# A change to a kernel

A Trainium2 kernel in raw Bass. Each change is traced through the code before it is run; then its result is given, and at the end why.

## The inputs

From the reference program:

~~~python
kernel_name = 'mk_gnn_preln_d4_gnn_r8_c96fd2'
~~~

The reference program's inputs, by name, type and shape:

~~~text
x: float32 [12500, 96]
src: int32 [200000]
dst: int32 [200000]
edge_attr_96: float32 [200000, 96]
L0_gnn_W0: float32 [2, 96, 96]
L0_gnn_b0: float32 [2, 96]
L0_gnn_W1: float32 [2, 96, 96]
L0_gnn_b1: float32 [2, 96]
L0_gnn_W2: float32 [2, 192, 96]
L0_gnn_b2: float32 [2, 96]
L1_gnn_W: float32 [96, 96]
L1_gnn_b: float32 [96]
L2_gnn_W1: float32 [96, 96]
L2_gnn_b1: float32 [96]
L2_gnn_W2: float32 [96, 96]
L2_gnn_b2: float32 [96]
L2_gnn_W3: float32 [96, 96]
L2_gnn_b3: float32 [96]
L3_gnn_Wm1: float32 [192, 96]
L3_gnn_bm1: float32 [96]
L3_gnn_Wm2: float32 [96, 96]
L3_gnn_bm2: float32 [96]
L3_gnn_Wu1: float32 [192, 96]
L3_gnn_bu1: float32 [96]
L3_gnn_Wu2: float32 [96, 96]
L3_gnn_bu2: float32 [96]
~~~

## The kernel

This version passes the check below. Parts that the changes do not touch are left out, as marked.

~~~python
from contextlib import ExitStack
import concourse.bass as bass
from concourse import mybir
F32 = mybir.dt.float32
I32 = mybir.dt.int32
I16 = mybir.dt.int16
F16 = mybir.dt.float16
BF16 = mybir.dt.bfloat16
FP8 = mybir.dt.float8e4
U8 = mybir.dt.uint8
ALU = mybir.AluOpType
ACT = mybir.ActivationFunctionType
AX = mybir.AxisListType.X
N, D = 12500, 96
E = 200000
NT = 98
NPAD = NT * 128
P = 128
TPG = 8
GE = P * TPG
# ... lines 21 to 27 left out
WIN = 128
# ... lines 29 to 34 left out
PASS_BLOCKS = (58, 56, 58, 58, 58, 56)
# ... lines 36 to 39 left out
BLOCKS_BEFORE = [sum(PASS_BLOCKS[:a]) for a in range(7)]
GROUPS_BEFORE = [sum(PASS_GROUPS[:a]) for a in range(7)]
LEAST, LEAST_DG = min(PASS_BLOCKS), min(PASS_DG)
FIRST_BANK = [sum(b - 1 for b in PASS_BLOCKS[:a]) % 2 for a in range(6)]
LAST_BANK = [(FIRST_BANK[a] + PASS_BLOCKS[a] - 1) % 2 for a in range(6)]
DT = DG * TPG
TURNS, SLOTS, SIDE = 11, 8, 5
TURNS_SLOTS = TURNS * SLOTS
AC = 7
ACW = NT // AC * WIN
# ... lines 50 to 56 stand in the diff
def tables_landed(a, d, m):
    extra = sum(b in EARLY_PASSES for b in range(1, a)) if m < 4 else 0
    own = a in EARLY_PASSES and (d > 1 and m < 4 or d == 1 and m == 3)
    return 16 * (sum(PASS_BLOCKS[1:a]) + extra + d + 1 + own)
FAR = -1.0e6
# ... lines 62 to 67 left out
MW = NT * WN
# ... lines 69 to 87 left out
PIECES_FIRST = 10
# ... lines 89 to 100 left out
PW, PQ = 3 * D + 2, 3 * D
TURN_AT = 3
HALVES, UNITS = 2, 2 * TURNS
# ... lines 104 to 107 left out
def unit_slots(a):
    slots, free = {}, 0
    for u in range(TURNS - 1):
        done = (PASS_HEADS[a] + SIDE * (u + 1)) * AC + TURN_AT + 1
        first = max(free, next(t for t in range(TURNS * SLOTS) if pieces_before(a, t + 1) >= done))
# ... lines 113 to 117 left out
def units_in(a, t):
    return [(half, u, t - UNIT_SLOTS[a][half, u]) for u in range(TURNS - 1) for half in range(HALVES)
            if 0 <= t - UNIT_SLOTS[a][half, u] < 4]
PHASES = ("in", "l0a", "l0b", "l1", "l2a", "l2b", "l2c")
PRODUCT_AFTER = {"l0b": 4, "l1": 1, "l2a": 1, "l2b": 1, "l2c": 1}
PER = {"uns": (0, 1, 1, 0, 0, 0, 0), "ags": (0, 1, 1, 1, 1, 1, 1), "hts": (0, 1, 1, 0, 0, 0, 0), "out": (0, 1, 1, 1, 1, 1, 1),
# ... lines 124 to 128 left out
def build(nc, t, out):
    ctx = ExitStack()
    with ctx:
# ... lines 132 to 137 left out
        tables = [dram(f"table{k}", (P, NT * D)) for k in range(2)]
# ... lines 139 to 141 left out
        xres = dram("xres", (P, NT * D))
# ... lines 143 to 150 left out
        PARTS = sb("PARTS", [P, NT * PW], BF16)
# ... lines 152 to 173 left out
        AB = [work[:, 2048 + k * ACW // 4:2048 + (k + 1) * ACW // 4].bitcast(U8) for k in range(AC)]
# ... lines 175 to 258 left out
        w_m1 = wt(8, D, 2)
# ... lines 260 to 264 left out
        PS = ctx.enter_context(nc.psum_tensor("PS", [P, 8, 512], F32))
# ... lines 266 to 275 left out
        S = {name: sem(f"n_{name}") for name in PER}
        R = {name: sem(f"r_{name}") for name in PER if PER[name][1]}
# ... lines 278 to 280 left out
        n_last, r_last = sem("n_last"), sem("r_last")
        n_xlast = sem("n_xlast")
        n_beside = sem("n_beside")
        p_ld = [sem(f"p_ld{m}") for m in range(AC)]
# ... lines 285 to 313 left out
        d_ld = {m: sem(f"d_ld{m}") for m in LOADED}
        d_mm = sem("d_mm")
        d_cp = sem("d_cp")
        d_turn = sem("d_turn")
        d_add = sem("d_add")
# ... lines 319 to 323 left out
        TURN_B, PRE_B, OUT_B = (4, 3), ((5, 6), (2, 3)), (1, 7)
# ... lines 325 to 327 left out
        def dense_bank(a, d):
            return 2 + (FIRST_BANK[a] + d) % 2
# ... lines 330 to 335 left out
        def at(s, name, phase):
            return 0 if s is R else UNITS * sum(PER[name][:phase])
        def prev(s, name, phase, v):
            return v * PER[name][phase] + (at(s, name, phase) + 1)
        def this(s, name, phase, v, n=0):
            return v * PER[name][phase] + (at(s, name, phase) + n + 2)
# ... lines 342 to 347 left out
        def tiles(half, u):
            if half == 0:
                return u * 5, 5, u * 2
            return u * 4 + SPLIT, 3 if isinstance(u, int) and u == TURNS - 1 else 4, u * 2 + 1
# ... lines 352 to 364 left out
        def u3(ap, n):
            return ap[:, 0:n * D].rearrange("p (j f) -> p j f", f=D)
# ... lines 367 to 374 left out
        def before(s, name, phase, half, u):
            return prev(s, name, phase, 0 if apart(phase, half, u) else tiles(half, u)[2])
        def before16(s, name, phase, half, u):
            return prev16(s, name, phase, 0 if apart(phase, half, u) else tiles(half, u)[2])
        def buffers(phase, half, u):
            if apart(phase, half, u):
                return XC_2, SQ_2, H_2, HTS_2, NPT_2, XL_2, SQ_2, AGS_2, st[4:8]
            return XC, SQ, H, HTS, NPT, XL, SQ, AGS[phase > 1], st[0:4]
        def banks(phase, half, u):
            return (5, 3 - LAST_BANK[phase - 1]) if apart(phase, half, u) else (6, 4)
        def halves_bank(phase, half, u):
            return 2 if apart(phase, half, u) else 4
        def halves_of(phase, half, u, m):
            n, bank = tiles(half, u)[1], halves_bank(phase, half, u)
            both = PS[:, bank:bank + -(-n // 2), :].rearrange("p b c -> p (b c)")[:, 0:n * 256]
            return both.rearrange("p (j c) -> p j c", c=256)[:, :, m * D:(m + 1) * D]
        def prod_of(bank, n):
            return PS[:, bank, 0:n * D].rearrange("p (j f) -> p j f", f=D)
        def turned_at(banks_of, j):
            return PS[0:D, banks_of[1], j * P:(j + 1) * P] if j < 4 else PS[0:D, banks_of[0], 0:P]
        def parts_of(phase, half, u):
            t0, n, _ = tiles(half, u)
            rows = (PARTS[:, bass.ds(t0 * PW, n * PW)].rearrange("p (j q) -> p j q", q=PW) if phase == 0 else
                    buffers(phase, half, u)[4][:, 0:n * PQ].rearrange("p (j q) -> p j q", q=PQ))
# ... lines 399 to 407 left out
        def _(sp):
# ... lines 409 to 413 left out
            first = (GROUPS - 1) * GE
# ... lines 415 to 465 left out
            def load_pieces(a, d, m, n, landed=None):
                sp.wait_ge(d_mm, d * AC + (BLOCKS_BEFORE[a] * AC + m + n))
                sp.nop(nofuse=True)
                sp.dma_start(AB_BYTES[:, m * ACW:(m + n) * ACW],
                             amat_rows[bass.ds(block_row(a, d) * P, P), m * ACW:(m + n) * ACW]
                             ).then_inc(d_ld[m] if landed is None else landed, 16)
# ... lines 472 to 474 left out
            def load_parts(a, pieces):
                for m in pieces:
                    w = NT // AC * PQ
                    sp.dma_start(PARTS[:, m * w:(m + 1) * w], newparts[a % 2][:, m * w:(m + 1) * w]).then_inc(p_ld[m], 16)
            def load_part_tiles(a, t0, t1, landed):
                sp.dma_start(PARTS[:, t0 * PQ:t1 * PQ], newparts[a % 2][:, t0 * PQ:t1 * PQ]).then_inc(landed, 16)
            def late_parts(a):
# ... lines 482 to 487 left out
                for m in EARLY:
                    sp.wait_ge(p_ld[m], parts_landed(a, m, False))
# ... lines 490 to 492 left out
            def new_parts(a):
                with sp.If(fast > 0):
# ... lines 495 to 497 left out
                    for m in range(AC):
                        sp.wait_ge(d_mm, BLOCKS_BEFORE[a] * AC + m + 1)
# ... lines 500 to 517 left out
            for v in range(UNITS):
                t0, n, _ = tiles(v % 2, v // 2)
                sp.wait_ge(S["lo"], this(S, "lo", 0, v))
# ... lines 521 to 530 left out
            with sp.If(fast > 0):
                sp.wait_ge(f_acc, 2 + GG)
                sp.wait_ge(d_add, 1 + DB)
# ... lines 534 to 541 left out
            for a in range(1, 6):
                if a > 1:
                    new_parts(a)
                with sp.If(fast > 0):
                    first = 2 if a in EARLY_PASSES else 1
# ... lines 547 to 555 left out
            def table_window(g, k, reused=True):
# ... lines 557 to 559 left out
                sp.dma_start(QW[:, k, :], qtable[bass.ds(base, WIN), :]).then_inc(e_q[k], 16)
# ... lines 561 to 650 left out
        def _(pool):
# ... lines 652 to 764 left out
        def _(act):
            def load_in(v):
                t0, n, _ = tiles(v % 2, v // 2)
# ... lines 768 to 770 left out
                act.dma_start(u3(XIN[v % 4], whole_tiles), rows_dram(t["x"], t0, whole_tiles)).then_inc(n_in[v % 4], 16)
# ... lines 772 to 784 left out
            act.sem_inc(S["ev"], 1)
# ... lines 786 to 791 left out
            def copy_turned_parts(s, phase, half, u):
                t0, n, v = tiles(half, u)
                hts, at_banks = buffers(phase, half, u)[3], banks(phase, half, u)
                act.wait_ge(s["uns"], this(s, "uns", phase, v))
# ... lines 796 to 800 left out
                last.then_inc(s["hts"], 1)
# ... lines 802 to 807 left out
            def clear(s, phase, half, u):
                t0, n, v = tiles(half, u)
                if PHASES[phase] in ("l0a", "l0b", "l2c"):
                    act.wait_ge(s["ags"], this(s, "ags", phase, v))
# ... lines 812 to 814 left out
            def square(s, phase, half, u, part=0):
                _, n, v = tiles(half, u)
# ... lines 817 to 819 left out
            def root(s, phase, half, u, part=0):
                _, n, v = tiles(half, u)
# ... lines 822 to 826 left out
            def store_rows(s, phase, half, u):
                t0, n, v = tiles(half, u)
                h, xl = (buffers(phase, half, u)[k] for k in (2, 5))
                if PHASES[phase] == "l2c":
                    act.wait_ge(s["pqc"], this(s, "pqc", phase, v))
                else:
                    act.wait_ge(s["h"], this(s, "h", phase, v))
                act.dma_start(tables[phase % 2][:, bass.ds(t0 * D, n * D)], h[:, 0:n * D]).then_inc(s["tab"], 16)
                if PHASES[phase] in ("l0b", "l1", "l2c"):
                    act.dma_start(xres[:, bass.ds(t0 * D, n * D)], xl[:, 0:n * D]).then_inc(s["res"], 16)
            def first_part(s, phase, half, u):
                t0, n, v = tiles(half, u)
                whole = buffers(phase, half, u)[6 if PHASES[phase] == "l2c" else 2]
                if PHASES[phase] == "l2c":
                    act.wait_ge(s["pqc"], this(s, "pqc", phase, v))
                    act.wait_ge(s["par"], prev16(s, "par", phase, 0))
                    act.wait_ge(s["q"], before16(s, "q", phase, half, u))
                else:
                    act.wait_ge(s["h"], this(s, "h", phase, v))
# ... lines 846 to 848 left out
                act.activation(parts_of(phase, half, u)[0], u3(whole, n), ACT.Copy).then_inc(s["hi"], 1)
            def second_part(s, phase, half, u):
                t0, n, v = tiles(half, u)
                left = buffers(phase, half, u)[1] if phase else RIN
                act.wait_ge(s["r1"], this(s, "r1", phase, v))
                act.nop(nofuse=True)
                act.activation(parts_of(phase, half, u)[1], u3(left, n), ACT.Copy).then_inc(s["mid"], 1)
            def store_parts(s, phase, half, u):
                t0, n, v = tiles(half, u)
                act.wait_ge(s["mid"], this(s, "mid", phase, v))
                act.wait_ge(s["lo"], this(s, "lo", phase, v))
# ... lines 860 to 866 left out
            def evict(phase, half, u):
                t0, n, v = tiles(half, u)
                hts, at_banks = buffers(phase, half, u)[3], banks(phase, half, u)
                act.wait_ge(S["tr"], this(S, "tr", phase, v))
                act.nop(nofuse=True)
                if PHASES[phase] == "l2c":
                    act.wait_ge(S["pq"], before(S, "pq", phase, half, u))
# ... lines 874 to 882 left out
                last.then_inc(S["ev"], 1)
                if PHASES[phase] == "l2c":
                    act.wait_ge(S["ev"], this(S, "ev", phase, v))
                    act.dma_start(hturned[:, bass.ds(t0 * P, n * P)], hts[0:D, 0:n * P]).then_inc(S["ht"], 16)
            def load_x(phase, half, u, first=False):
                t0, n, v = tiles(half, u)
                xl = buffers(phase, half, u)[5]
                if not first:
                    act.wait_ge(S["h"], before(S, "h", phase, half, u))
                    act.wait_ge(S["res"], before16(S, "res", phase, half, u))
                act.nop(nofuse=True)
                loaded = n_xlast if apart(phase, half, u) else S["xl"]
                if PHASES[phase] != "l0b":
                    act.dma_start(xl[:, 0:n * D], xres[:, bass.ds(t0 * D, n * D)]).then_inc(loaded, 16)
# ... lines 897 to 899 left out
                act.dma_start(u3(xl, n - cut), rows_dram(src, t0, n - cut)).then_inc(loaded, 16)
# ... lines 901 to 912 left out
            def step(s, phase, q, half, u, begun=False):
                name = PHASES[phase]
                if name in ("l0a", "l0b") and q == 0:
                    copy_turned_parts(s, phase, half, u)
                if q == 0:
                    stage(s, phase, half, u)
                    clear(s, phase, half, u)
                if name in ("l0a", "l0b", "l1", "l2c") and q == 1:
                    square(s, phase, half, u)
                    root(s, phase, half, u)
                if name == "l0b" and q == 2:
                    square(s, phase, half, u, 1)
                    root(s, phase, half, u, 1)
                if name != "l2c" and q == (2 if name == "l0b" else 1):
                    store_rows(s, phase, half, u)
                    first_part(s, phase, half, u)
                if name != "l2c" and q == (3 if name == "l0b" else 2):
                    second_part(s, phase, half, u)
                if name in ("l1", "l2a", "l2b") and q == 2 or name == "l2c" and q == 1:
                    evict(phase, half, u)
                if name != "l2c" and q == (2 if name == "l0a" else 3):
                    store_parts(s, phase, half, u)
                if name == "l2c" and q == 3:
                    if not begun:
                        rows_and_first(s, phase, half, u)
                    second_part(s, phase, half, u)
# ... lines 939 to 950 stand in the diff
                for half in range(HALVES):
                    clear(s, phase, half, u)
                for part in range(PER["xc"][phase]):
                    for half in range(HALVES):
                        square(s, phase, half, u, part)
                    for half in range(HALVES):
                        root(s, phase, half, u, part)
                if name == "l2c":
# ... lines 959 to 965 stand in the diff
                        second_part(s, phase, half, u)
                    for half in range(HALVES):
                        store_parts(s, phase, half, u)
                    return
                if inside:
                    act.wait_ge(n_beside, 16 * phase)
                    act.sem_inc(s["par"], 16)
                for half in range(HALVES):
                    first_part(s, phase, half, u)
                for half in range(HALVES):
                    second_part(s, phase, half, u)
                for half in range(HALVES):
                    store_parts(s, phase, half, u)
                for half in range(HALVES):
                    store_rows(s, phase, half, u)
                for half in range(HALVES):
                    if name in ("l1", "l2a", "l2b"):
                        evict(phase, half, u)
# ... lines 984 to 1002 left out
            def place_quad(q):
# ... lines 1004 to 1008 left out
                if q % QUADS == 0 and b >= 2:
                    act.wait_ge(d_mm, AC * b)
# ... lines 1011 to 1019 left out
            def first_pass():
                at_r = {0: (0, stage_clear), 1: (0, copy_turned_parts), 4: (0, square), 6: (0, root),
                        8: (0, rows_and_first), 10: (0, second_part), 12: (0, store_parts)}
                for q in range(DB * QUADS):
# ... lines 1024 to 1027 left out
                    for half, r0 in enumerate((6, 22)):
                        if r == r0 and half == 0:
                            act.wait_ge(d_add, 1 + HEAD + SIDE * i)
                        if r == r0 and half == 1:
                            act.wait_ge(f_acc, 2 + SLOTS * i + UNIT_AT - SKIP)
# ... lines 1033 to 1036 left out
                act.wait_ge(d_add, 1 + DB)
# ... lines 1038 to 1045 left out
            def nodes(s, phase):
                with act.Fori(0, TURNS - 1) as u:
                    for half in range(HALVES):
                        unit(s, phase, half, u)
                last_x(phase)
                last_units(s, phase)
            def beside(a):
                if a == 1:
                    degrees()
                for t in range(TURNS * SLOTS):
                    units = units_in(a, t)
                    if PHASES[a + 1] == "l2c":
# ... lines 1058 to 1064 stand in the diff
                            act.wait_ge(f_acc, GROUPS_BEFORE[a] + SLOTS * (u + 1) + UNIT_AT - PASS_SKIP[a] + 2)
                        step(S, a + 1, q, half, u, begun=True)
                if PHASES[a + 1] == "l0b":
                    for half in range(HALVES):
# ... lines 1069 to 1075 stand in the diff
            def index(g, k, when, used, done, first=0):
                act.wait_ge(used, when)
                act.nop(nofuse=True)
                act.activation(IDX[:, k, :], SRC[:, bass.ds(g * TPG + first * TPG, TPG)], ACT.Copy).then_inc(done, 1)
            def indices(a):
# ... lines 1081 to 1116 left out
            def extras(a):
                with act.If(n_extra > 0):
# ... lines 1119 to 1122 left out
                    with act.Fori(0, EXTRA) as j:
# ... lines 1124 to 1126 left out
                        act.activation(IDX[:, 0, :], SRC[:, bass.ds(g * TPG, TPG)], ACT.Copy).then_inc(x_idx, 1)
# ... lines 1128 to 1140 left out
            with act.If(fast == 0):
# ... lines 1142 to 1145 left out
                act.wait_ge(S["tab"], 16 * done(S, "tab", 1))
                act.wait_ge(S["par"], 16 * done(S, "par", 1))
                nodes(R, 1)
                act.wait_ge(R["tab"], 16 * done(R, "tab", 1))
                act.wait_ge(R["par"], 16 * done(R, "par", 1))
            for a in range(1, 6):
# ... lines 1152 to 1158 left out
                with act.Else():
# ... lines 1160 to 1164 left out
                    for m in range(AC):
                        act.wait_ge(p_ld[m], 16 * a)
# ... lines 1167 to 1182 left out
        def _(dve):
# ... lines 1184 to 1186 left out
            dve.sem_inc(S["pqc"], 1)
# ... lines 1188 to 1327 left out
            def then(s, phase, v, n, ins):
                n[0] += 1
                if phase and isinstance(v, int) and v == UNITS - 1:
                    own, first = (r_last, 0) if s is R else (n_last, sum(PER["chain"][1:phase]))
                    ins.then_inc(own, 1)
                    dve.wait_ge(own, first + n[0])
                    return
                first = 0 if s is R else at(s, "chain", phase) - sum(PER["chain"][1:phase])
                ins.then_inc(s["chain"], 1)
                dve.wait_ge(s["chain"], v * PER["chain"][phase] + (first + n[0]))
            def centred(s, phase, half, u, n, src):
                _, size, v = tiles(half, u)
# ... lines 1340 to 1342 left out
                dve.tensor_tensor(xc, src, per_node(mean, size), ALU.add).then_inc(s["xc"], 1)
            def variance(s, phase, half, u, part=0):
                _, size, v = tiles(half, u)
                sq, cols = buffers(phase, half, u)[1], buffers(phase, half, u)[8]
                dve.wait_ge(s["sq"], stat(s, "sq", phase, half, u, part))
                dve.reduce_sum(cols[1][:, 0:size], u3(sq, size), AX).then_inc(s["var"], 1)
            def inverse(s, phase, half, u, n, part=0):
                _, size, v = tiles(half, u)
# ... lines 1351 to 1353 left out
            def h_free(s, phase, half, u):
                dve.wait_ge(s["tab"], before16(s, "tab", phase, half, u))
# ... lines 1356 to 1358 left out
                if phase > 2:
                    dve.wait_ge(S["tr"], before(S, "tr", phase, half, u))
            def residual(phase, half, u):
# ... lines 1362 to 1364 left out
                else:
                    dve.wait_ge(S["xl"], tiles(half, u)[2] * 16 + 16 * (at(S, "xl", phase) - ahead + 2))
            def begin(s, phase, half, u, n, part=0):
                name = PHASES[phase]
                t0, size, v = tiles(half, u)
# ... lines 1370 to 1372 left out
                if part == 0:
                    dve.wait_ge(s["out"], this(s, "out", phase, v))
# ... lines 1375 to 1380 left out
                    dve.wait_ge(s["read"], this(s, "read", phase, v))
# ... lines 1382 to 1390 left out
            def finish(s, phase, half, u, n, part=0):
                name = PHASES[phase]
                t0, size, v = tiles(half, u)
# ... lines 1394 to 1399 left out
                if name == "l0a":
                    h_free(s, phase, half, u)
                    dve.tensor_tensor(rows, prod, per_node(inv, size), ALU.mult).then_inc(s["h"], 1)
                    dve.wait_ge(s["h"], this(s, "h", phase, v))
                    dve.sem_inc(s["read"], 1)
                    return
                if name == "l0b" and part == 0:
                    dve.tensor_tensor(xc, prod, per_node(inv, size), ALU.mult).then_inc(s["read"], 1)
                    dve.wait_ge(s["read"], this(s, "read", phase, v))
# ... lines 1409 to 1420 left out
            def chain(s, phase, half, u, part=0):
# ... lines 1422 to 1426 left out
            def rest(s, phase, half, u):
                t0, size, v = tiles(half, u)
                bufs = buffers(phase, half, u)
                dve.wait_ge(s["hi"], this(s, "hi", phase, v))
                dve.tensor_tensor(u3(bufs[1] if phase else RIN, size), u3(bufs[6 if PHASES[phase] == "l2c" else 2], size),
                                  parts_of(phase, half, u)[0], ALU.subtract).then_inc(s["r1"], 1)
            def third_part(s, phase, half, u):
                t0, size, v = tiles(half, u)
                parts = parts_of(phase, half, u)
                left = buffers(phase, half, u)[1] if phase else RIN
                dve.wait_ge(s["mid"], this(s, "mid", phase, v))
                dve.tensor_tensor(parts[2], u3(left, size), parts[1], ALU.subtract).then_inc(s["lo"], 1)
            def halves(half, u):
                t0, size, v = tiles(half, u)
                bufs = buffers(6, half, u)
                dve.wait_ge(S["pq"], this(S, "pq", 6, v))
# ... lines 1443 to 1448 stand in the diff
                for part in range(max(1, PER["xc"][phase])):
                    for half in range(HALVES):
                        begin(s, phase, half, u, n[half], part)
                    for half in range(HALVES):
                        if PER["xc"][phase]:
                            variance(s, phase, half, u, part)
                    for half in range(HALVES):
# ... lines 1456 to 1462 stand in the diff
                    third_part(s, phase, half, u)
            def step(s, phase, q, after, half, u):
                name = PHASES[phase]
                if name == "l0b":
                    if after and q in (1, 2):
                        chain(s, phase, half, u, q - 1)
                elif q == 1 and after == (name != "l2c"):
                    chain(s, phase, half, u)
                if name == "l2c":
                    if q == 3 and not after:
                        halves(half, u)
                    if q == 3 and after:
                        rest(s, phase, half, u)
                        third_part(s, phase, half, u)
                    return
                if not after:
                    return
                if q == (3 if name == "l0b" else 2):
                    rest(s, phase, half, u)
                if q == (2 if name == "l0a" else 3):
                    third_part(s, phase, half, u)
# ... lines 1484 to 1514 left out
            def node_in():
                after = {1: first_rows, 2: starts, 4: lists, 5: lists_out, 6: rows_of_t2, 7: weights, 9: guards}
                consts()
                for v in range(UNITS):
# ... lines 1519 to 1521 left out
                    t0, size, _ = tiles(half, u)
# ... lines 1523 to 1595 left out
            def messages(k, v, outs, done, first=0):
                for b in range(2):
                    dve.wait_ge(outs, v + (b + 1 + first))
# ... lines 1599 to 1602 left out
            def ready(a):
                if a in (1, 2, 6):
                    dve.wait_ge(S["clr"], done(S, "clr", a))
                elif a:
                    dve.wait_ge(S["ev"], done(S, "ev", a))
# ... lines 1608 to 1613 left out
            def add(g, k, v, sums, accs, rows, net=False, first=0, dense=None, accumulated=None):
# ... lines 1615 to 1617 left out
                if dense is not None:
                    dve.wait_ge(d_add, dense)
# ... lines 1620 to 1637 left out
            def beside(a):
                g0, b0, dg, skip, blocks_in, groups_in = (of[a] for of in (
                    GROUPS_BEFORE, BLOCKS_BEFORE, PASS_DG, PASS_SKIP, PASS_BLOCKS, PASS_GROUPS))
                def sum_parts(d):
                    bank, tile = dense_bank(a, d), dense_tile(d)
                    dve.wait_ge(d_mm, d * AC + (b0 + 2) * AC)
                    dve.tensor_reduce(tile[:, 0:D], PS[:, bank, 0:3 * D].rearrange("p (m f) -> p f m", m=3), AX,
                                      ALU.add).then_inc(d_cp, 1)
                def add_block(d, windows):
                    block_cols = AGG[0:D, block_nodes(a, d):block_nodes(a, d) + WIN]
                    dve.wait_ge(d_turn, d + (b0 + 1))
                    dve.wait_ge(f_acc, windows + (g0 + 2))
                    dve.wait_ge(d_add, d + (b0 + 1))
                    dve.tensor_tensor(block_cols, block_cols, PS[0:D, dense_bank(a, d), 3 * P:4 * P], ALU.add
                                      ).then_inc(d_add, 1)
                def window(t):
# ... lines 1654 to 1657 left out
                    if g + 2 < groups_in:
                        make(g + 2, t % 2, g + (g0 + 3), f_sum, f_oh, first=dg, tiles_of=OHB)
                def add_window(g, k, blocks):
                    base = load(dve, ET.DVE, BASE_I[0:1, bass.ds(g + dg, 1)], N - 1)
                    dve.wait_ge(f_turn, g + (g0 - PASS_GROUPS[0] + 1))
                    dve.wait_ge(f_acc, g + (g0 + 2))
                    dve.wait_ge(d_add, blocks + (b0 + 1))
                    accumulate(D, base, PS[0:D, k, 3 * P:4 * P]).then_inc(f_acc, 1)
                def first_halves(units):
                    for half, u, q in units:
                        if q == 1:
                            step(S, a + 1, q, False, half, u)
# ... lines 1670 to 1680 stand in the diff
                    for k, piece in enumerate(pieces):
                        d, m = divmod(piece, AC)
                        if m == TURN_AT and d:
                            add_block(d - 1, max(0, t - skip))
                        if m == AC - 1:
                            sum_parts(d)
                        if k == min(PRODUCT_AFTER[PHASES[a + 1]], len(pieces) - 1):
# ... lines 1688 to 1694 stand in the diff
                ready(a)
                for t in range(TURNS * SLOTS):
                    if a == 1 and t == SLOTS:
                        degrees()
# ... lines 1699 to 1704 stand in the diff
                chains = {}
                def sum_parts(d):
                    tile = DSB[d % 3]
                    dve.wait_ge(d_mm, (d + 2) * AC)
                    dve.tensor_reduce(tile[:, 0:D], PS[:, 2 + d % 2, 0:3 * D].rearrange("p (m f) -> p f m", m=3), AX,
                                      ALU.add)
                    dve.tensor_copy(tile[:, D:D + 1], PS[:, 2 + d % 2, 3 * D:3 * D + 1]).then_inc(d_cp, 1)
                def add_block(d):
# ... lines 1713 to 1715 left out
                    dve.wait_ge(d_add, d + 1)
                    dve.tensor_tensor(block_cols, block_cols, PS[0:rows, 2 + d % 2, 3 * P:4 * P], ALU.add
                                      ).then_inc(d_add, 1)
# ... lines 1719 to 1902 left out
            with dve.If(fast == 0):
                dve.wait_ge(f_sum, 2 + GG)
                dve.wait_ge(S["clr"], done(S, "clr", 1))
                dve.wait_ge(S["tab"], 16 * done(S, "tab", 1))
# ... lines 1907 to 1912 left out
                dve.wait_ge(R["tab"], 16 * done(R, "tab", 1))
# ... lines 1914 to 1933 left out
        def _(pe):
# ... lines 1935 to 1962 left out
            def unsplit(s, phase, half, u):
                t0, n, v = tiles(half, u)
                width = PW if phase == 1 else PQ
                pe.wait_ge(s["hts"], before(s, "hts", phase, half, u))
# ... lines 1967 to 1973 left out
            def own_product(s, phase, half, u):
                t0, n, v = tiles(half, u)
                hts = buffers(phase, half, u)[3]
                pe.wait_ge(s["hts"], this(s, "hts", phase, v))
# ... lines 1978 to 1980 left out
            def product(s, phase, half, u, own=True):
                name = PHASES[phase]
                t0, n, v = tiles(half, u)
                hts, ags = (buffers(phase, half, u)[k] for k in (3, 7))
                sums = lambda j, rows: ags[0:rows, j * P:(j + 1) * P]
                if name in ("l0a", "l0b"):
                    pe.wait_ge(s["hts"], this(s, "hts", phase, v))
                else:
                    pe.wait_ge(s["read"], before(s, "read", phase, half, u))
                    pe.wait_ge(S["ev"], before(S, "ev", phase, half, u))
                if name == "l2c":
                    pe.wait_ge(S["pqc"], before(S, "pqc", phase, half, u))
                pe.wait_ge(s["ags"], this(s, "ags", phase, v))
# ... lines 1994 to 2005 left out
            def turned(phase, half, u):
                t0, n, v = tiles(half, u)
                h = buffers(phase, half, u)[2]
                pe.wait_ge(S["h"], this(S, "h", phase, v))
                pe.wait_ge(S["read"], this(S, "read", phase, v))
                for j in range(n):
                    last = pe.transpose(turned_at(banks(phase, half, u), j), h[:, j * D:(j + 1) * D], ident[:, :])
                last.then_inc(S["tr"], 1)
            def halves(half, u):
                t0, n, v = tiles(half, u)
                hts = buffers(6, half, u)[3]
                pe.wait_ge(S["ev"], this(S, "ev", 6, v))
                bank = halves_bank(6, half, u)
                for j in range(n):
# ... lines 2020 to 2038 stand in the diff
                    unsplit(s, phase, half, u)
                if q == 0 and after:
                    product(s, phase, half, u)
                if after and q == 2 and name in ("l1", "l2a", "l2b"):
                    turned(phase, half, u)
                if after and q == 2 and name == "l2c":
                    halves(half, u)
# ... lines 2046 to 2067 left out
            def first_layer(k, q, done, tiles_in=TPG):
                for b in range(-(-tiles_in // 4)):
                    bank, n = PRE_B[k][b], min(tiles_in - 4 * b, 4)
# ... lines 2071 to 2095 left out
            def all_groups(a, rows):
                with pe.Fori(0, GROUPS // 2) as i:
                    for k in range(2):
                        group(k, i * 2 + (a * GROUPS + k), i * (16 * TPG) + (a % 4 * GROUPS // 2 + 1) * 16 * TPG,
                              a_rows[a // 4][k], a_oh, a_sum, a_acc, rows)
                with pe.If(n_extra > 0):
                    pe.wait_ge(a_acc, 2 + (a + 1) * GROUPS)
                    with pe.Fori(0, EXTRA) as j:
# ... lines 2104 to 2113 stand in the diff
                    pe.wait_ge(f_rows[t % PLACE], landed(a, t))
                    pe.wait_ge(f_acc, g0 + g + 1)
                    tiles_in = TAIL_TILES if g == groups_in - 1 else TPG
                    for n in range(tiles_in):
                        last = pe.matmul(PS[:, t % 2, 0:PQ], OHB[t % 2][:, n, :], GP[t % PLACE][:, n, :],
                                         start=(n == 0), stop=(n == tiles_in - 1))
                    last.then_inc(f_sum, 1)
# ... lines 2121 to 2132 stand in the diff
                    if d == 1 and m == 3 and a in EARLY_PASSES:
                        pe.wait_ge(d_ld[0], tables_landed(a, d, m))
                    if m == 0:
                        pe.wait_ge(d_add, d + b0)
                    if d == 0:
# ... lines 2138 to 2161 stand in the diff
                                 ).then_inc(d_turn, 1)
                def slot(t):
                    for half, u, q in units_in(a, t):
                        if q == 0:
                            step(S, a + 1, 0, False, half, u)
                    first, end = pieces_before(a, t), pieces_before(a, t + 1)
                    for p in range(first, end):
# ... lines 2169 to 2176 stand in the diff
                            pe.wait_ge(S["read"], done(S, "read", a))
                            name = "hts" if a < 3 else "ev"
                            pe.wait_ge(S[name], done(S, name, a))
                        piece(d, m)
                        if p == PIECES_FIRST - 1 and a in EARLY_PASSES:
                            late_tiles()
                        if p == first and t > skip:
                            turn_window(t - 1)
                        if p == min(first + PRODUCT_AFTER[PHASES[a + 1]], end - 1):
                            products(t)
                    if first == end:
# ... lines 2188 to 2201 left out
                for t in range(TURNS * SLOTS):
                    slot(t)
                begun = PHASES[a + 1] == "l0b"
                if begun:
                    unsplit(S, a + 1, 0, TURNS - 1)
                    pe.wait_ge(d_add, b0 + blocks_in)
                    unsplit(S, a + 1, 1, TURNS - 1)
                turn_sums(blocks_in - 1)
                turn_window(TURNS * SLOTS - 1)
                if begun:
# ... lines 2212 to 2218 stand in the diff
                        pe.wait_ge(b_oh, w // 4 + 1)
                    if w >= 3:
                        pe.wait_ge(b_ev, w - 2)
                    pe.matmul(PS[:, BUILD_B[w % 3], 0:MW + WN], PRING[:, w % RING, :], MRING[:, w % RING, :],
# ... lines 2223 to 2248 left out
                def beside(q):
# ... lines 2250 to 2268 left out
                    if q == DB * QUADS - 3:
                        pe.wait_ge(d_add, DB)
# ... lines 2271 to 2283 left out
                for d in range(DB):
                    pe.wait_ge(b_ev, WPB * (d + 1))
                    if d >= 2:
                        pe.wait_ge(d_add, d)
                    w = 0
                    for j in range(NT):
# ... lines 2290 to 2297 left out
                        if j % (NT // AC) == NT // AC - 1:
                            last.then_inc(d_mm, 1)
                turn_group(GG - 1)
                turn_sums(DB - 1)
                pe.wait_ge(d_add, 1 + DB)
# ... lines 2303 to 2362 left out
            for a in range(1, 6):
                with pe.If(fast > 0):
                    with_dense(a)
                with pe.Else():
                    if a == 1:
                        for m in range(AC):
                            pe.wait_ge(p_ld[m], 16)
# ... lines 2370 to 2437 left out
~~~

## The check

Each version is built for the chip and then run in the instruction-level simulator with its race detector on. The run must end, and the outputs must be finite and agree with the reference within bounds. A version can fail by a data race, a semaphore race, a deadlock, NaN or inf, wrong values, a read of memory that it has not written, or a refusal by the build. The simulator fills memory that was never written with NaN and refuses most reads of bytes that still belong to an earlier tile.

## Change 1, to the kernel above

~~~diff
--- before.py
+++ after.py
@@ -50,7 +50,8 @@
 LOADS = ((0, 4), (4, 3))
 LOADED = [m for m, n in LOADS]
 EARLY = {3: (42, 50, 56), 6: (84, 91, 98)}
-EARLY_PASSES = (1, 5)
+EARLY_PASSES = (1, 2, 3, 5)
+EARLY_AHEAD = (3,)
 def parts_landed(a, m, late=True):
     twice = sum(b in EARLY_PASSES for b in range(1, a)) if m in EARLY else 0
     return 16 * (a + twice + (late and m in EARLY and a in EARLY_PASSES))
@@ -939,12 +940,23 @@
                     store_parts(s, phase, half, u)
                 if q == 3:
                     next_x(phase, half, u)
-            def last_units(s, phase, inside=False):
+            def final_rows(half, u):
+                t0, n, v = tiles(half, u)
+                if half == 0:
+                    first = at(S, "chain", 6) - sum(PER["chain"][1:6])
+                    act.wait_ge(S["chain"], v * PER["chain"][6] + first + 6)
+                else:
+                    act.wait_ge(n_last, sum(PER["chain"][1:6]) + 6)
+                act.dma_start(tables[0][:, bass.ds(t0 * D, n * D)], buffers(6, half, u)[2][:, 0:n * D]
+                              ).then_inc(S["tab"], 16)
+            def last_units(s, phase, inside=False, ending=()):
                 name, u = PHASES[phase], TURNS - 1
                 for half in range(HALVES):
                     if name in ("l0a", "l0b") and not inside:
                         copy_turned_parts(s, phase, half, u)
                     stage(s, phase, half, u)
+                for older in ending:
+                    step(s, phase, 3, *older, begun=True)
                 if inside and name in ("l0b", "l1", "l2c"):
                     for half in range(HALVES):
                         load_x(phase, half, u)
@@ -959,7 +971,11 @@
                     for half in range(HALVES):
                         evict(phase, half, u)
                     for half in range(HALVES):
-                        store_rows(s, phase, half, u)
+                        final_rows(half, u)
+                    for half in range(HALVES):
+                        t0, n, _ = tiles(half, u)
+                        act.dma_start(xres[:, bass.ds(t0 * D, n * D)], buffers(phase, half, u)[5][:, 0:n * D]
+                                      ).then_inc(s["res"], 16)
                     for half in range(HALVES):
                         first_part(s, phase, half, u)
                     for half in range(HALVES):
@@ -1058,7 +1074,10 @@
                         for half, u, q in units:
                             if q == 3:
                                 rows_and_first(S, a + 1, half, u)
+                    ending = [(half, u) for half, u, q in units if q == 3 and t == TURNS * SLOTS - 1]
                     for half, u, q in sorted(units, key=lambda unit: unit[2]):
+                        if (half, u) in ending:
+                            continue
                         if q == 0 and half == 0:
                             act.wait_ge(d_add, BLOCKS_BEFORE[a] + PASS_HEADS[a] + SIDE * (u + 1) + 1)
                         if q == 0 and half == 1:
@@ -1069,7 +1088,7 @@
                         copy_turned_parts(S, a + 1, half, TURNS - 1)
                 act.wait_ge(d_add, 1 + BLOCKS_BEFORE[a + 1])
                 act.wait_ge(f_acc, 2 + GROUPS_BEFORE[a + 1])
-                last_units(S, a + 1, True)
+                last_units(S, a + 1, True, ending)
             def degrees():
                 act.wait_ge(s_dv, DEGREES)
                 act.activation(DINV[:, :], DEG[:, :], ACT.Sqrt).then_inc(s_rt, 1)
@@ -1443,6 +1462,15 @@
                 dve.wait_ge(S["tr"], this(S, "tr", 6, v))
                 then(S, 6, v, [5], dve.tensor_copy(u3(bufs[2], size), halves_of(6, half, u, 0)))
                 dve.tensor_copy(u3(bufs[6], size), halves_of(6, half, u, 1)).then_inc(S["pqc"], 1)
+            def final_rows(half, u):
+                t0, size, v = tiles(half, u)
+                dve.wait_ge(S["pq"], this(S, "pq", 6, v))
+                dve.wait_ge(S["tr"], this(S, "tr", 6, v))
+                then(S, 6, v, [5], dve.tensor_copy(u3(buffers(6, half, u)[2], size), halves_of(6, half, u, 0)))
+            def final_wholes(half, u):
+                t0, size, v = tiles(half, u)
+                dve.wait_ge(S["pq"], this(S, "pq", 6, v, HALVES))
+                dve.tensor_copy(u3(buffers(6, half, u)[6], size), halves_of(6, half, u, 1)).then_inc(S["pqc"], 1)
             def last_units(s, phase):
                 name, u = PHASES[phase], TURNS - 1
                 n = [[0], [0]]
@@ -1456,7 +1484,9 @@
                         finish(s, phase, half, u, n[half], part)
                 if name == "l2c":
                     for half in range(HALVES):
-                        halves(half, u)
+                        final_rows(half, u)
+                    for half in range(HALVES):
+                        final_wholes(half, u)
                 for half in range(HALVES):
                     rest(s, phase, half, u)
                 for half in range(HALVES):
@@ -1670,11 +1700,14 @@
                 def slot(t):
                     pieces = range(pieces_before(a, t), pieces_before(a, t + 1))
                     blocks = max(0, (pieces_before(a, t) - TURN_AT - 1) // AC)
+                    units = units_in(a, t)
+                    for half, u, q in units:
+                        if q == 3 and t == TURNS * SLOTS - 1:
+                            step(S, a + 1, q, False, half, u)
                     if t > skip:
                         add_window(t - 1 - skip, (t - 1) % 2, blocks)
-                    units = units_in(a, t)
                     for half, u, q in units:
-                        if q != 1:
+                        if q != 1 and not (q == 3 and t == TURNS * SLOTS - 1):
                             step(S, a + 1, q, False, half, u)
                     if not pieces:
                         first_halves(units)
@@ -1688,7 +1721,10 @@
                             first_halves(units)
                     if t >= skip:
                         window(t)
-                    for half, u, q in units_in(a, t):
+                    if t < TURNS * SLOTS - 1:
+                        older_halves(units)
+                def older_halves(units):
+                    for half, u, q in units:
                         step(S, a + 1, q, True, half, u)
                 for k in range(2):
                     make(k, (k + skip) % 2, g0 + 2, f_sum, f_oh, first=dg, tiles_of=OHB)
@@ -1699,6 +1735,7 @@
                     slot(t)
                 add_block(blocks_in - 1, groups_in - 1)
                 add_window(groups_in - 1, (SLOTS - 1) % 2, blocks_in)
+                older_halves(units_in(a, TURNS * SLOTS - 1))
                 last_units(S, a + 1)
             def first_pass():
                 rows, added = D + 1, {"blocks": 0, "groups": 0}
@@ -2020,19 +2057,33 @@
                     last = pe.matmul(PS[:, bank + j // 2, j % 2 * 256:j % 2 * 256 + 2 * D], hts[0:D, j * P:(j + 1) * P],
                                      w_m1, start=True, stop=True)
                 last.then_inc(S["pq"], 1)
-            def last_units(s, phase, begun=False):
+            def final_halves(half, u, m):
+                t0, n, v = tiles(half, u)
+                hts = buffers(6, half, u)[3]
+                if m == 0:
+                    pe.wait_ge(S["ev"], this(S, "ev", 6, v))
+                bank = halves_bank(6, half, u)
+                for j in range(n):
+                    first = j % 2 * 256 + m * D
+                    last = pe.matmul(PS[:, bank + j // 2, first:first + D], hts[0:D, j * P:(j + 1) * P],
+                                     w_m1[:, m * D:(m + 1) * D], start=True, stop=True)
+                last.then_inc(S["pq"], 1)
+            def last_units(s, phase, begun=False, inside=False):
                 name, u = PHASES[phase], TURNS - 1
                 if name in ("l0a", "l0b") and not begun:
                     for half in range(HALVES):
                         unsplit(s, phase, half, u)
                 for half in range(HALVES):
                     product(s, phase, half, u, own=not begun)
+                if inside and phase in EARLY_AHEAD:
+                    early_tiles(phase)
                 if name in ("l1", "l2a", "l2b", "l2c"):
                     for half in range(HALVES):
                         turned(phase, half, u)
                 if name == "l2c":
-                    for half in range(HALVES):
-                        halves(half, u)
+                    for m in range(2):
+                        for half in range(HALVES):
+                            final_halves(half, u, m)
             def step(s, phase, q, after, half, u):
                 name = PHASES[phase]
                 if q == 0 and not after and name in ("l0a", "l0b"):
@@ -2104,10 +2155,26 @@
                         pe.wait_ge(x_oh, j + (a * EXTRA + 1))
                         pe.wait_ge(x_rows[a // 4], j * (16 * TPG) + (a % 4 * EXTRA + 1) * 16 * TPG)
                         window_sums(0, rows, x_sum)
+            piece_tiles = NT // AC
+            def tile_sums(a, d, first, end):
+                for j in range(first, end):
+                    m, jj = divmod(j, piece_tiles)
+                    last = pe.matmul(PS[:, dense_bank(a, d), 0:PQ], AB[m][:, jj * WIN:(jj + 1) * WIN].bitcast(FP8),
+                                     PARTS[:, j * PQ:j * PQ + PQ], start=(j == 0), stop=(j == NT - 1))
+                return last
+            def early_tiles(a):
+                pe.wait_ge(d_add, BLOCKS_BEFORE[a] + 1)
+                for m in range(AC):
+                    if m in LOADED:
+                        pe.wait_ge(d_ld[m], tables_landed(a, 0, m))
+                    pe.wait_ge(p_ld[m], parts_landed(a, m, False))
+                    pe.nop(nofuse=True)
+                    last = tile_sums(a, 0, m * piece_tiles, EARLY[m][1] if m in EARLY else (m + 1) * piece_tiles)
+                    if m < 3:
+                        last.then_inc(d_mm, 1)
             def with_dense(a):
                 g0, b0, skip, blocks_in, groups_in = (of[a] for of in (
                     GROUPS_BEFORE, BLOCKS_BEFORE, PASS_SKIP, PASS_BLOCKS, PASS_GROUPS))
-                piece_tiles = NT // AC
                 def gathered(t):
                     g = t - skip
                     pe.wait_ge(f_oh, g0 + g + 1)
@@ -2121,12 +2188,6 @@
                 def turn_window(t):
                     pe.wait_ge(f_cp, g0 - PASS_GROUPS[0] + t - skip + 1)
                     pe.transpose(PS[0:D, t % 2, 3 * P:4 * P], WSB[t % 2], ident[:, :]).then_inc(f_turn, 1)
-                def tile_sums(d, first, end):
-                    for j in range(first, end):
-                        m, jj = divmod(j, piece_tiles)
-                        last = pe.matmul(PS[:, dense_bank(a, d), 0:PQ], AB[m][:, jj * WIN:(jj + 1) * WIN].bitcast(FP8),
-                                         PARTS[:, j * PQ:j * PQ + PQ], start=(j == 0), stop=(j == NT - 1))
-                    return last
                 def piece(d, m):
                     if m in LOADED:
                         pe.wait_ge(d_ld[m], tables_landed(a, d, m))
@@ -2138,24 +2199,14 @@
                         pe.wait_ge(d_add, b0 + 1)
                         pe.wait_ge(p_ld[m], parts_landed(a, m))
                     pe.nop(nofuse=True)
-                    last = tile_sums(d, m * piece_tiles, (m + 1) * piece_tiles)
+                    last = tile_sums(a, d, m * piece_tiles, (m + 1) * piece_tiles)
                     if a not in EARLY_PASSES or d * AC + m >= PIECES_FIRST:
                         last.then_inc(d_mm, 1)
-                def early_tiles():
-                    pe.wait_ge(d_add, b0 + 1)
-                    for m in range(AC):
-                        if m in LOADED:
-                            pe.wait_ge(d_ld[m], tables_landed(a, 0, m))
-                        pe.wait_ge(p_ld[m], parts_landed(a, m, False))
-                        pe.nop(nofuse=True)
-                        last = tile_sums(0, m * piece_tiles, EARLY[m][1] if m in EARLY else (m + 1) * piece_tiles)
-                        if m < 3:
-                            last.then_inc(d_mm, 1)
                 def late_tiles():
                     pe.wait_ge(p_ld[3], parts_landed(a, 3))
-                    tile_sums(0, EARLY[3][1], EARLY[3][2]).then_inc(d_mm, 1)
+                    tile_sums(a, 0, EARLY[3][1], EARLY[3][2]).then_inc(d_mm, 1)
                     pe.wait_ge(p_ld[6], parts_landed(a, 6))
-                    tile_sums(0, EARLY[6][1], EARLY[6][2]).then_inc(d_mm, 3 + PIECES_FIRST - AC)
+                    tile_sums(a, 0, EARLY[6][1], EARLY[6][2]).then_inc(d_mm, 3 + PIECES_FIRST - AC)
                 def turn_sums(d):
                     pe.wait_ge(d_cp, d + (b0 + 1))
                     pe.transpose(PS[0:D, dense_bank(a, d), 3 * P:4 * P], dense_tile(d)[:, 0:D], ident[:, :]
@@ -2169,8 +2220,8 @@
                         d, m = divmod(p, AC)
                         if m == TURN_AT and d:
                             turn_sums(d - 1)
-                        if p == 0 and a in EARLY_PASSES:
-                            early_tiles()
+                        if p == 0 and a in EARLY_PASSES and a not in EARLY_AHEAD:
+                            early_tiles(a)
                         if d == 0 and a in EARLY_PASSES:
                             continue
                         if p == AC:
@@ -2212,7 +2263,7 @@
                     for half in range(HALVES):
                         own_product(S, a + 1, half, TURNS - 1)
                 pe.wait_ge(d_add, 1 + b0 + blocks_in)
-                last_units(S, a + 1, begun)
+                last_units(S, a + 1, begun, True)
             def first_pass():
                 def build_window(w):
                     if w % 4 == 0:
~~~

### Trace

1. The hunks, in order.
- Constants: `EARLY_PASSES` grows from (1, 5) to (1, 2, 3, 5), and `EARLY_AHEAD = (3,)` is new. This touches `parts_landed`, `tables_landed`, `p_ld`, `d_ld`, and `d_mm`.
- ACT: new `final_rows` waits on `chain` or `n_last` and stores H to `tables[0]`. `last_units` takes `ending`, and the `xres` stores come after the row stores.
- ACT `beside`: units with q == 3 in slot 87 move behind the last `stage` calls.
- DVE: `final_rows` and `final_wholes` replace `halves` in the last l2c unit.
- DVE `beside`: the first half of q == 3 in slot 87 comes before `add_window`. The second half comes after the final adds.
- PE: `final_halves(half, u, m)` replaces `halves` in the last l2c unit, giving four `pq` increments in place of two.
- PE: `tile_sums` and `early_tiles` move outward, and `early_tiles(3)` runs inside `last_units` of phase 3.

2. Are the moved names bound? `early_tiles` and `tile_sums` are functions of the PE block defined before the pass bodies are called. `tile_sums` gets `a` in all three callers, and `piece_tiles` = 14. `older_halves` is defined in DVE `beside` before `slot` is called. `ending` keeps the value from t = 87. The names resolve.

3. Which bank does `early_tiles(3)` write? The sums of b-1 are 57, 112, 169, 226, 283, so FIRST_BANK = 0,1,0,1,0,1 and LAST_BANK = 1,0,1,0,1,0. `dense_bank(3, 0)` is bank 3. The last units of phase 3 use (6, 4) and, apart, (5, 3-LAST_BANK[2]) = (5, 2). Bank 3 held block 57 of pass 2, and its add is covered by `pe.wait_ge(d_add, BLOCKS_BEFORE[a] + 1)`. The bank is free.

4. Can `early_tiles(3)` wait for parts that need PE itself? The last units cover tiles 50..54 and, going by the late range, 95..97. The early range omits 50..55 and 91..97. It needs tiles 45..49, stored by u = 9 half 0. If that unit is in `ending`, ACT stores it after `stage`, which follows `d_add` and `f_acc`. DVE reaches `older_halves` right after those adds, and l1's third part needs only `mid`. ACT and DVE do not need the PE transposes for this. The SP lines issuing early loads are left out, so their exact waits cannot be checked. No printed cycle appears.

5. Do the `d_mm` counts still add up? The waits imply an offset of 7: `sum_parts(0)` waits for (b0+2)*7. `early_tiles` gives 3, `late_tiles` gives 1 and then 3+10-7 = 6, total 10. Pieces from index 10 on give 1 each. For m = 3 of d = 1, `tables_landed` adds one load on `d_ld[0]`, with the matching wait in `piece`. The totals agree for passes 2 and 3.

6. Is bank 2 safe for pass 3 block 1 while ACT evicts the last turned unit? At p == AC, PE waits `S["read"]`, and for a = 3 it waits `S["ev"]`. Pass 2 starts in bank 2 while its apart unit holds bank 3, and `hts` guards block 1. The `continue` for d == 0 could skip a `turn_window` if one fell within the first pieces; PASS_SKIP is left out, so that stays open.

7. Does the delayed step in slot 87 form a cycle? For l2c, DVE does `halves` first and gives `pqc`. ACT then does `rows_and_first` and gives `hi`. ACT next waits on `d_add` and `f_acc`, and DVE supplies both before `rest`. ACT's `second_part` waits on `r1` after `stage`. For l0b, DVE gives `r1` in `older_halves` and ACT's delayed step consumes it. Each chain moves forward.

8. Do ACT's final row waits match? DVE `then` with n = [5] gives index 6. Half 0 has v = 20, and both sides use `v * PER["chain"][6] + first + 6`. Half 1 has v = 21 and uses `n_last` at sum(PER["chain"][1:6]) + 6. Both name the completion of the copy into H, so the DMA reads finished rows. The residual was settled before the transposes that had to precede these copies.

9. `pq` in phase 6, with one increment per earlier unit: before the last units it is at+21. PE issues m0h0, m0h1, m1h0, m1h1, giving at+22, 23, 24, 25. DVE `final_rows` waits for at+22 and at+23. `final_wholes` waits with n = 2, at+24 and at+25. The data dependencies are right.

10. What may PE do while DVE copies the m = 0 halves? Half 0 has n = 5 and `halves_bank` 4, so both m write banks 4, 5 and 6. Column start is `j % 2 * 256 + m * D`: m = 0 uses 0..95 and 256..351, m = 1 uses 96..191 and 352..447. Once `pq` reaches at+22, DVE reads m = 0 in banks 4..6. PE proceeds through m0h1 and then m1h0, which writes banks 4..6. The only wait in `final_halves` is under `if m == 0:` and is on `ev`. Nothing makes m = 1 wait for DVE's `chain`.

11. Half 1 has n = 3 and starts at bank 2, so it uses banks 2 and 3. DVE reads its m = 0 after at+23, while m1h1 writes the same two banks. Again no wait orders them. All 128 output partitions are written, so every quadrant is shared.

12. Do disjoint columns make this safe? The Trainium skill's PSUM page says a TensorE write and a VectorE access to one bank and quadrant at once collide even at different addresses, and that semaphores must guard by bank. The old `halves` wrote both columns in one matmul and raised `pq` after the last one, so DVE read only afterwards. Elsewhere, `pe.wait_ge(d_add, d + b0)` orders reads of columns 384..511 before writes of 0..287 in the same bank, a guard needed only at bank level. The new split has no such guard.

13. Could timing keep them apart? DVE reads 480 elements of half 0 from PSUM, about half a microsecond or more at one element per cycle. PE has three narrow matmuls of m0h1 before m1h0. Overlap is likely, and the order is missing on every schedule.

14. Weighing: a missing bank-level order between `final_halves(…, 1)` and DVE `final_rows` is the definite finding, first met at the end of pass 5. The remaining doubt is whether the detector counts disjoint columns in one bank. The unseen SP loads and PASS_SKIP are lesser risks. The forecast is a PSUM bank conflict reported as a race.

Verdict before the run: it fails with a data race (chance of passing: 27 in 100).

### Result

The version failed with a data race.

~~~text
PsumBankConflict: PSUM bank conflict (core 0): DVE READ(PS) and the earlier PE WRITE(PS) both use PSUM bank 4, partitions 0-31, and nothing orders them: the earlier instruction is PE instruction #42236 and engine DVE is only synchronized with PE instructions through #42231.
Prior Instruction I-102331 :  PE Matmult out=[dt.float32@PS_set+2400:[[4096, 128], [1, 96]]] in=[dt.float32@W_set+864:[[1728, 96], [1, 96]], dt.float32@work_set+6944:[[11720, 96], [1, 128]]] start_tensor_calc=True stop_tensor_calc=True tile_size=(128, 128) tile_position=(0, 0) 
Current Instruction I-48603 : DVE TensorCopy wait:S[n_tr]>=88 out=[dt.float32@work_set+6336:[[11720, 128], [1, 480]]] in=[dt.float32@PS_set+2048:[[4096, 128], [256, 5], [1, 96]]]  update:S[n_chain]++1
~~~

## Trying a fix

Steps 10 to 12 found this fault: PS_set+2400 is bank 4, column 352, thus `final_halves(0, u, 1)`, j = 1, and the DVE read is half 0's `final_rows`. Each m = 1 group needs that copy's completion, already counted by `chain` or `n_last`, keeping the early row stores.

~~~diff
--- before.py
+++ after.py
@@ -2063,4 +2063,9 @@
                 if m == 0:
                     pe.wait_ge(S["ev"], this(S, "ev", 6, v))
+                elif half == 0:
+                    first = at(S, "chain", 6) - sum(PER["chain"][1:6])
+                    pe.wait_ge(S["chain"], v * PER["chain"][6] + first + 6)
+                else:
+                    pe.wait_ge(n_last, sum(PER["chain"][1:6]) + 6)
                 bank = halves_bank(6, half, u)
                 for j in range(n):
~~~

Each m = 1 group now follows the completed DVE read of its own banks: 4 to 6 for half 0, 2 and 3 for half 1. `final_rows` needs only the m = 0 increments, `ev` and `tr`, so no cycle arises. The counts equal those of ACT's `final_rows`. The remaining risk is a later fault behind this one, likely in left-out code that follows phase 6; a pass is favoured. Chance of passing: 85 in 100.

The patched version passed the check.

The pass confirms that waiting for the copies into H suffices, so the patch cures the fault; on a chip it was not run. It gives up running each m = 1 group beside the DVE read of its own half's m = 0 columns, while the early row stores stay. The `n_last` wait for half 1 was not tested alone. The second fault that the forecast feared in left-out code did not show.

## Why change 1 failed

The rule that decides the case goes by bank and quadrant, not by column, and the Trainium skill's PSUM page gives it. Before the change, `halves` raised `pq` only after both column ranges were written, so no write of the same unit was left to meet the DVE read.

A chip would be exposed too: the page reports `PSUM_COLLISION`, status 1004 and mostly wrong read data when such accesses overlap.

The trace in hindsight. The forecast was right. Step 10 decided it, with the missing wait before m = 1, and step 12 supplied the bank rule.

The result settles step 14's doubt whether disjoint columns in one bank count: they do. Step 11's second pair, m1h1 against the half 1 read in banks 2 and 3, was equally unordered; the message does not name it, and the patched version orders it through `n_last`. Step 4 rested on left-out SP loads and step 6 left PASS_SKIP open. The patched version's simulator run ended without a failure from either.

To carry over. When one PSUM result is split into two matmul batches so that a reader may start after the first, check by bank and quadrant, not by column, that the second batch either writes another bank or another quadrant, or waits for the reader.
